# A change to a kernel

A Trainium2 kernel in raw Bass. Each change is traced through the code before it is run; then its result is given, and at the end why.

## The inputs

From the reference program:

~~~python
kernel_name = 'mk_cond_seq_d1_seqx_r4_3995c1'
~~~

The reference program's inputs, by name, type and shape:

~~~text
x: float32 [8, 512, 256]
cond_2048: float32 [8, 512]
mask_BxS_ff1: float32 [8, 512]
L0_cond_norm_w: float32 [256]
L0_cond_norm_b: float32 [256]
L0_cond_q_w: float32 [256, 256]
L0_cond_q_b: float32 [256]
L0_cond_k_w: float32 [256, 256]
L0_cond_k_b: float32 [256]
L0_cond_v_w: float32 [256, 256]
L0_cond_v_b: float32 [256]
L0_cond_emb_w: float32 [512, 512]
L0_cond_emb_b: float32 [512]
L0_cond_sb_norm_w: float32 [256]
L0_cond_sb_norm_b: float32 [256]
L0_cond_out_w: float32 [256, 256]
L0_cond_out_b: float32 [256]
~~~

## The kernel

This version passes the check below. Parts that the changes do not touch are left out, as marked.

~~~python
from contextlib import ExitStack
import concourse.bass as bass
from concourse import mybir
F32 = mybir.dt.float32
BF16 = mybir.dt.bfloat16
ALU = mybir.AluOpType
ACT = mybir.ActivationFunctionType
AXIS_X = mybir.AxisListType.X
P = 128
B, T, D = 8, 512, 256
HEADS = 16
HD = D // HEADS
TE = 512
EPS = 1e-5
MASKED = 1000000.0
CH = T // P
KD = D // P
KE = TE // P
GH = 4
NG = HEADS // GH
# ... lines 21 to 27 stand in the diff
PARTS = 3
COPIES = PARTS + 1
HALF = P // 2
ROWS_PROD = 3 * HD
ROWS_MX = PARTS + ROWS_PROD
ROW_MAX = ROWS_MX
ROWS_ALL = HALF + ROWS_MX
VW = 32
X_DMAS = 2
WEIGHT_DMAS = 2 * KD + 2 + 2
EMB_DMAS = 6
# ... lines 39 to 60 stand in the diff
def job_at(b, step):
    if step < 0:
        b, step = b - 1, step + STEPS
    at = FIRST_JOBS.get(step) if isinstance(b, int) and b == -1 else step
    if at is None or not job_exists(at, b):
        return None
    kind, i, db = JOBS[at]
    return kind, i, b + db
def late_at(b, step, place):
    table = LATE_FIRST if isinstance(b, int) and b == -1 else LATE
    if (step, place) not in table:
        return None
    at, back = table[step, place]
    if not job_exists(at, b + back):
        return None
    kind, i, db = JOBS[at]
    return kind, i, b + back + db
def turn_at(b, step):
    i = TURNS.get(step)
    if i is None or not exists(b + i // NG):
        return None
    return i % NG, b + i // NG
def exists(batch):
    return not isinstance(batch, int) or 0 <= batch < B
def job_exists(at, b):
    kind, _, db = JOBS[at]
    if isinstance(b, int) and b == B and kind in ("hturn", "outp"):
        return False
    return exists(b + db)
def wait(engine, semaphore, count):
    if not isinstance(count, int) or count > 0:
        engine.wait_ge(semaphore, count)
def wait_apart(engine, met, semaphore, count):
    if not isinstance(count, int):
        engine.wait_ge(met, 1)
    wait(engine, semaphore, count)
def attention_layer(nc, x, cond, mask, norm_w, norm_b, q_w, q_b, k_w, k_b, v_w, v_b,
                    emb_w, emb_b, sb_w, sb_b, out_w, out_b, out):
    with ExitStack() as ctx:
# ... lines 100 to 128 left out
        mask_bias = sb("mask_bias", [B, T])
        mask_rest = sb("mask_rest", [B, 2, T])
        mask_parts = sb("mask_parts", [B, PARTS, T], BF16)
# ... lines 132 to 143 left out
        qk_full = sb("qk_full", [P, T])
        qk_rest = sb("qk_rest", [P, T])
        qk_parts = sb("qk_parts", [P, PARTS, T], BF16)
        q_rows = sb("q_rows", [P, NG, GH, T], BF16)
        k_rows = sb("k_rows", [P, NG, GH, T], BF16)
        negmax = sb("negmax", [P, 2, GH * CH])
        max_parts = sb("max_parts", [GH * CH, 2, 2, P], BF16)
# ... lines 151 to 153 left out
        probs = sb("probs", [P, P_SLOTS, GH, T])
        y_t = sb("y_t", [P, T])
        y_recip = sb("y_recip", [P, CH, GH])
# ... lines 157 to 169 left out
        st_ps = [psum(f"st_ps{i}", [P, T]) for i in range(ST_BANKS)]
        mx_ps = [psum(f"mx_ps{i}", [P, 2, T]) for i in range(PAIRS)]
        pv_ps = psum("pv_ps", [P, T])
        job_ps = psum("job_ps", [P, T])
        qk_dram = nc.dram_tensor("qk_dram", (NG, COPIES, HD, 2 * GH, T), BF16, kind="Internal").ap()
        mask_dram = nc.dram_tensor("mask_dram", (B, PARTS, T), BF16, kind="Internal").ap()
# ... lines 176 to 181 left out
        mask_saved = sem("mask_saved")
        copies_saved = sem("copies_saved")
        rows_filled = [sem(f"rows_filled{i}") for i in range(NG)]
        max_filled = [sem(f"max_filled{i}") for i in range(NG)]
# ... lines 186 to 188 left out
        q_preset = sem("q_preset")
        k_preset = sem("k_preset")
# ... lines 191 to 199 left out
        setup_chain = sem("setup_chain")
# ... lines 201 to 211 left out
        turned = {k: sem(f"{k}_done") for k in ("proj", "yturn", "cturn", "xturn", "hturn", "outp", "vproj")}
        max_done = sem("max_done")
        exp_done = sem("exp_done")
        part0_ready = sem("part0_ready")
        rest_ready = sem("rest_ready")
        part1_ready = sem("part1_ready")
        part2_ready = sem("part2_ready")
        max_split = sem("max_split")
# ... lines 220 to 244 left out
        def emptied(kind, i, batch):
            if kind == "proj":
                return part0_ready, NG * batch + i + 1
            if kind == "yturn":
                return y_ready, NG * batch + i + 1
            of = {"xturn": xt_ready, "vproj": v_plain_ready, "hturn": h_lin_ready, "outp": out_ready}[kind]
# ... lines 251 to 257 stand in the diff
            if isinstance(b, int) and b == -1:
                return {7: (xt_ready, 1), 8: (mask_col_ready, 1)}.get(t)
            for back in range(t - 1, t - STEPS, -1):
                if isinstance(b, int) and b == 0 and back < 0:
                    return None
                job = job_at(b, back)
# ... lines 264 to 266 left out
        def run(engine, body, stop=B - 1):
            for b in (-1, 0, 1):
                body(b)
            with engine.Fori(2, stop) as b:
                body(b)
            for b in range(stop, B + 1):
                body(b)
        last_ps = [[mx_ps[i][:, k, :] for k in range(KD)] for i in range(2)]
# ... lines 275 to 280 stand in the diff
            def keep_warm(ps, count):
                for _ in range(count):
                    pe.matmul(ps[:, :], warm_in[:, 0:P], warm_in[:, :], start=True, stop=True)
            pe.wait_ge(warm_ready, 1)
            keep_warm(pv_ps, 8)
            pe.wait_ge(consts_ready, 1)
            pe.wait_ge(mask_loaded, 16)
# ... lines 288 to 294 stand in the diff
                    mm = pe.transpose(st_ps[1][:, k * B:(k + 1) * B], cond_silu[:, k * P:(k + 1) * P], ident[0:B, 0:B])
                mm.then_inc(cond_turned, 1)
            def embedding(m):
                if m == 0:
                    pe.wait_ge(cond_ready, 1)
                    pe.wait_ge(emb_loaded, EMB_DMAS * 16)
                    pe.wait_ge(v_plain_ready, 2)
                for k in range(KE):
                    mm = pe.matmul(job_ps[:, m * B:(m + 1) * B], w_e[:, k, m * P:(m + 1) * P], cond_t[:, k, :],
                                   start=(k == 0), stop=(k == KE - 1))
                mm.then_inc(emb_ready, 1)
            def max_quad(b, t):
                ahead = t + MAX_LEAD
                mb, step = (b, ahead) if ahead < STEPS else (b + 1, ahead - STEPS)
                if not exists(mb):
                    return
                g, c = step // CH, step % CH
                if c == 0:
                    pe.wait_ge(rows_filled[g], ROW_DMAS * 16 * (mb + 1))
                    if isinstance(mb, int) and mb == 0 and g == 0:
                        pe.wait_ge(part0_ready, 2)
                        pe.wait_ge(v_plain_ready, 1)
                for j in range(PAIRS):
                    wait(pe, max_done, PAIRS * (STEPS * mb + step - 1) + j + 1)
                    if j == 1 and turn_at(b, t):
                        turn, turn_b = turn_at(b, t)
                        pe.wait_ge(max_split, NG * turn_b + turn + 1)
                    for half in range(2):
                        base, h = HALF * half, PAIRS * half + j
                        pe.matmul(mx_ps[j][:, half, :], q_rows[base:base + ROWS_MX, g, h, c * P:(c + 1) * P],
                                  k_rows[base:base + ROWS_MX, g, h, :], start=True, stop=True,
                                  tile_position=(base, 0)).then_inc(max_ready, 1)
            def max_turn(b, t):
                if not turn_at(b, t):
                    return
                i, d = turn_at(b, t)
                pe.wait_ge(max_done, PAIRS * CH * (NG * d + i + 1))
                pe.transpose(mx_ps[1][0:GH * CH, 0, 0:P], negmax[:, i % 2, :], ident[:, :]).then_inc(turned["cturn"], 1)
            def st_unit(b, t, h):
                if not exists(b):
                    return
                g, c = t // CH, t % CH
                if c == 0 and h == 0:
                    pe.wait_ge(max_filled[g], 2 * 16 * (b + 1))
                    if isinstance(b, int) and b == 0 and g == 0:
                        pe.wait_ge(cond_ready, 1)
                        pe.wait_ge(part0_ready, NG - 1)
                u = GH * t + h
                wait(pe, exp_done, UNITS * b + u - ST_BANKS + 1)
                pe.matmul(st_ps[u % ST_BANKS][:, :], k_rows[0:ROWS_ALL, g, h, c * P:(c + 1) * P],
                          q_rows[0:ROWS_ALL, g, h, :], start=True, stop=True).then_inc(st_ready, 1)
            def pv_step(b, t):
                b, t = (b, t - 1) if t else (b - 1, STEPS - 1)
                if not exists(b):
                    return
                g, c = t // CH, t % CH
# ... lines 351 to 358 stand in the diff
                                   start=(c == 0), stop=(c == CH - 1), tile_position=(0, VW * h), skip_group_check=True)
                mm.then_inc(pv_done, 1)
            def last_rows():
                keep_warm(st_ps[0], WARM_LAST)
                for half in range(2):
                    pe.wait_ge(last_norm[half], 2)
# ... lines 365 to 369 left out
                keep_warm(st_ps[0], WARM_TAIL)
                for half in range(2):
# ... lines 372 to 374 left out
                        for k in range(KD):
                            mm = pe.matmul(last_out[half][:, c * D:(c + 1) * D], h_t[:, k, tok:tok + P], w_o[:, k, :],
                                           start=(k == 0), stop=(k == KD - 1))
                    mm.then_inc(turned["outp"], 1)
            def job(t, b):
                if not job_at(b, t):
# ... lines 381 to 387 stand in the diff
                if kind == "proj":
                    if isinstance(d, int) and d == 0 and i == 0:
                        pe.wait_ge(weights_loaded, WEIGHT_DMAS * 16)
                    pe.wait_ge(xt_ready, KD * (d + 1))
                    for k in range(KD):
                        mm = pe.matmul(ps, w_qk[:, k, i, :], x_norm_t[:, k, :], start=(k == 0), stop=(k == KD - 1))
                elif kind == "vproj":
# ... lines 395 to 400 left out
                elif kind == "xturn":
# ... lines 402 to 404 left out
                elif kind == "yturn":
# ... lines 406 to 408 left out
                elif kind == "hturn":
# ... lines 410 to 415 left out
                        tok = (2 * i + c) * P
                        for k in range(KD):
                            mm = pe.matmul(ps[:, c * D:(c + 1) * D], h_t[:, k, tok:tok + P], w_o[:, k, :],
                                           start=(k == 0), stop=(k == KD - 1))
                mm.then_inc(turned[kind], 1)
            def body(b):
# ... lines 422 to 435 stand in the diff
                        embedding(t - EMBEDDING_STEP)
                    if isinstance(b, int) and b == -1 and t in WARM_FIRST:
                        keep_warm(pv_ps, WARM_FIRST[t])
                if last_body(b):
                    last_rows()
            run(pe, body)
        @block.scalar
        def _(act):
# ... lines 444 to 446 left out
            def exp_unit(b, t, h):
                if not exists(b):
                    return
                u = GH * t + h
                if h == 0:
                    wait(act, pv_done, STEPS * b + t - P_SLOTS + 1)
                act.wait_ge(st_ready, UNITS * b + u + 1)
                act.activation(probs[:, t % P_SLOTS, h, :], st_ps[u % ST_BANKS][:, :], ACT.Exp).then_inc(exp_done, 1)
            def read_job(b, t, half):
                if not job_at(b, t):
                    return
# ... lines 458 to 463 stand in the diff
                elif kind == "hturn" and half == 1:
                    act.activation(h_lin[:, i, :], ps, ACT.Identity, bias=mod_now[:, 1, i:i + 1],
                                   scale=mod_now[:, 0, i:i + 1]).then_inc(h_lin_ready, 1)
                elif half == 1:
                    return
                elif kind == "proj":
                    act.wait_ge(turned["proj"], NG * d + i + 1)
                    wait(act, rest_ready, NG * d + i)
                    act.activation(qk_full[:, :], ps, ACT.Identity, bias=qkb_col[:, i:i + 1])
                elif kind == "xturn":
                    act.wait_ge(turned["xturn"], KD * d + i + 1)
                    wait(act, turned["proj"], NG * d)
                    act.activation(x_norm_t[:, i, :], ps, ACT.Identity, bias=nb_col[:, i:i + 1],
                                   scale=nw_col[:, i:i + 1]).then_inc(xt_ready, 1)
                elif kind == "vproj":
                    act.wait_ge(turned["vproj"], 2 * d + i + 1)
                    wait(act, v_biased_ready, NG * d)
                    act.copy(v_plain[:, 2 * i:2 * i + 2, :], ps.rearrange("p (c f) -> p c f", f=D)
                             ).then_inc(v_plain_ready, 1)
                elif kind == "hturn":
                    act.wait_ge(turned["hturn"], KD * d + i + 1)
                    act.wait_ge(mod_ready, d + 1)
# ... lines 486 to 491 stand in the diff
                if not exists(b):
                    return
                act.wait_ge(pv_done, STEPS * b + CH * (g + 1))
                wait(act, turned["yturn"], NG * b + g)
                act.copy(y_t[:, :], pv_ps[:, :]).then_inc(yt_ready, 1)
            def body(b):
                for t in range(STEPS):
                    exp_unit(b, t, 0)
                    exp_unit(b, t, 1)
                    read_job(b, t - 1, 1)
                    if t % CH == 0:
                        yt_copy(b, t)
# ... lines 504 to 509 stand in the diff
                act.wait_ge(mod_ready, B)
                act.wait_ge(h_ready, KD * (B - 1))
                for half in range(2):
                    at = half * 2 * P
                    for k in range(KD):
                        act.wait_ge(last_turned, KD * half + k + 1)
                        if k == 1:
                            act.wait_ge(last_lin, KD * half + 1)
                        act.activation(h_tanh[:, k, at:at + 2 * P], last_ps[half][k][:, 0:2 * P], ACT.Tanh,
                                       bias=mod_now[:, 1, k:k + 1], scale=mod_now[:, 0, k:k + 1]).then_inc(last_tanh, 1)
            run(act, body)
# ... lines 521 to 550 stand in the diff
                    dve.tensor_scalar(emb_t[:, m, :], job_ps[:, m * B:(m + 1) * B], eb_col[:, m:m + 1],
                                      1.0 if m < KD else 0.0, ALU.add, ALU.add).then_inc(setup_chain, 1)
                dve.wait_ge(setup_chain, 6 + 2 * KD)
                for k in range(KD):
                    dve.tensor_scalar(mod_full[:, 0, k, :], emb_t[:, k, :], sbw_col[:, k:k + 1], None, ALU.mult)
                    dve.scalar_tensor_tensor(mod_full[:, 1, k, :], emb_t[:, k, :], sbb_col[:, k:k + 1], emb_t[:, KD + k, :],
                                             ALU.mult, ALU.add).then_inc(setup_chain, 1)
                dve.wait_ge(setup_chain, 6 + 3 * KD)
                dve.tensor_scalar(mod_half[:, :, :, :], mod_full[:, :, :, :], 0.5, None, ALU.mult).then_inc(setup_done, 1)
            def max_pair(b, t, j):
                ahead = t + MAX_LEAD
                mb, step = (b, ahead) if ahead < STEPS else (b + 1, ahead - STEPS)
                if not exists(mb):
# ... lines 564 to 567 left out
                dve.wait_ge(max_ready, 2 * (PAIRS * (STEPS * mb + step) + j + 1))
# ... lines 569 to 572 left out
            def moments(raw, mv, negmean, vareps, bn, ready, d):
                dve.wait_ge(bn, CH * (2 * d + 1))
                dve.memset(spacer[:, :], 0.0)
                for c in range(CH):
                    dve.bn_aggr(mv[:, c, :], raw[:, c, :]).then_inc(bn, 1)
                dve.wait_ge(bn, CH * (2 * d + 2))
                dve.tensor_scalar(negmean[:, :], mv[:, :, 0], -1.0, None, ALU.mult)
# ... lines 580 to 586 stand in the diff
                if not turn_at(b, t):
                    return
                i, d = turn_at(b, t)
                ps, n = mx_ps[1][0:GH * CH, 0, 0:P], NG * d + i
                dve.wait_ge(turned["cturn"], n + 1)
                if not isinstance(d, int) or n >= 2:
                    lap, slot = (d, i - 2) if i >= 2 else (d - 1, i - 2 + NG)
                    dve.wait_ge(max_filled[slot], 2 * 16 * (lap + 1))
                dve.tensor_copy(max_parts[:, i % 2, 0, :], ps).then_inc(split_chain, 1)
                dve.wait_ge(split_chain, n + 1)
                dve.tensor_tensor(max_parts[:, i % 2, 1, :], ps, max_parts[:, i % 2, 0, :],
                                  ALU.subtract).then_inc(max_split, 1)
            def read_job(b, t):
# ... lines 600 to 603 left out
                if kind == "yturn":
                    by_head = ps[:, :].rearrange("p (c h w) -> p c h w", h=GH, w=VW)
                    dve.wait_ge(turned["yturn"], NG * d + i + 1)
# ... lines 607 to 610 left out
                    dve.tensor_tensor(y[:, :, i * GC:(i + 1) * GC].rearrange("p c (h l) -> p c h l", l=HD),
                                      by_head[:, :, :, 0:HD],
                                      y_recip[:, :, :].unsqueeze(3).broadcast_to((P, CH, GH, HD)),
                                      ALU.mult).then_inc(y_ready, 1)
                elif kind == "outp":
                    dve.wait_ge(turned["outp"], 2 * d + i + 1)
# ... lines 617 to 620 left out
            def late_job(b, t, place):
                if not late_at(b, t, place):
                    return
                kind, i, d = late_at(b, t, place)
                if kind == "proj":
                    n = NG * d + i
                    dve.wait_ge(rest_ready, n + 1)
                    wait(dve, copies_saved, 16 * COPIES * n)
                    dve.tensor_copy(qk_parts[:, 1, :], qk_rest[:, :]).then_inc(part1_ready, 1)
                elif kind == "hturn":
                    dve.wait_ge(h_lin_ready, KD * d + i + 1)
                    wait(dve, turned["outp"], 2 * d)
                    dve.scalar_tensor_tensor(h_t[:, i, :], h_tanh[:, i, :], 1.0, h_lin[:, i, :], ALU.add, ALU.mult
                                             ).then_inc(h_ready, 1)
            def x_stat(d, at):
                if at == 0:
                    dve.wait_ge(x_loaded, X_DMAS * 16 * (d + 1))
                    wait(dve, x_norm_ready, CH * d)
                if at < CH:
                    stats(x_in, x_stats, at, x_bn)
                else:
                    moments(x_stats, x_mv, x_negmean, x_vareps, x_bn, x_stat_ready, d)
            def y_stat(d, at):
                if at == 0:
                    dve.wait_ge(y_ready, NG * (d + 1))
                    wait(dve, y_norm_ready, CH * d)
                if at < CH:
                    stats(y, y_stats, at, y_bn)
                else:
                    moments(y_stats, y_mv, y_negmean, y_vareps, y_bn, y_stat_ready, d)
            def stats_at(b, t, place):
                first = isinstance(b, int) and b == -1
                if exists(b + 2) and not first:
                    for at in X_STAT.get((t, place), ()):
                        x_stat(b + 2, at)
                if first and (t, place) == (X_STAT_FIRST, 0):
                    for at in range(CH + 1):
                        x_stat(1, at)
                if exists(b - 1) and not last_body(b):
                    for at in Y_STAT.get((t, place), ()):
                        y_stat(b - 1, at)
            def last_stats(part):
                dve.wait_ge(y_ready, NG * (B - 1) + NG - 1 + part)
                first, stop = ((0, D - GC), (D - GC, D))[part]
                for c in range(CH):
                    dve.bn_stats(y_last_stats[:, c, part, :], y[:, c, first:stop]).then_inc(y_bn, 1)
            def last_rows():
# ... lines 668 to 676 left out
                dve.wait_ge(turned["hturn"], KD * (B - 1))
# ... lines 678 to 682 left out
                dve.wait_ge(turned["outp"], 2 * (B - 1))
                for half in range(2):
                    at = half * 2 * P
                    dve.wait_ge(last_turned, KD * half + KD)
                    for k in (1, 0):
                        if k == 0:
                            dve.wait_ge(last_tanh, KD * half + 1)
                        dve.tensor_scalar(h_lin[:, k, at:at + 2 * P], last_ps[half][k][:, 0:2 * P], mod_now[:, 0, k:k + 1],
# ... lines 691 to 693 left out
                    dve.scalar_tensor_tensor(h_t[:, :, at:at + 2 * P], h_tanh[:, :, at:at + 2 * P], 1.0,
                                             h_lin[:, :, at:at + 2 * P], ALU.add, ALU.mult).then_inc(last_h, 1)
                dve.wait_ge(res_ready, B)
                dve.wait_ge(out_saved, 2 * 16 * (B - 1))
                for half in range(2):
                    dve.wait_ge(turned["outp"], 2 * (B - 1) + half + 1)
                    dve.tensor_tensor(out_sb[:, 2 * half:2 * half + 2, :], last_out[half][:, :].rearrange("p (c f) -> p c f", f=D),
                                      x_res[:, 2 * half:2 * half + 2, :], ALU.add).then_inc(out_ready, 1)
            def body(b):
                if isinstance(b, int) and b == -1:
# ... lines 704 to 716 stand in the diff
                    late_job(b, t, 2)
                    stats_at(b, t, 2)
# ... lines 719 to 726 stand in the diff
                    last_rows()
            run(dve, body, B - 2)
        @block.gpsimd
        def _(pool):
            pool.memset(ident[:, :], 1.0).then_inc(pool_chain, 1)
            pool.memset(exponent[:, :], -0.5)
            pool.wait_ge(pool_chain, 1)
            pool.affine_select(ident[:, :], ident[:, :], pattern=[[-1, P]], compare_op=ALU.is_equal, fill=0.0,
                               base=0, channel_multiplier=1).then_inc(consts_ready, 1)
# ... lines 736 to 744 stand in the diff
                pool.wait_ge(pool_chain, 2)
                pool.memset(v_rows[:, :, :, HD:HD + 1], 1.0).then_inc(pool_chain, 1)
                pool.wait_ge(pool_chain, 3)
            def norm(src, dst, negmean, vareps, rstd, stat_ready, rstd_ready, norm_ready, d, chunks):
                pool.wait_ge(stat_ready, d + 1)
                pool.tensor_tensor(rstd[:, :], vareps[:, :], exponent[:, :], ALU.pow).then_inc(rstd_ready, 1)
# ... lines 751 to 762 left out
            def take_rest(b, i, db):
                if not exists(b + db):
                    return
                n = NG * (b + db) + i
                pool.wait_ge(part0_ready, n + 1)
                wait(pool, part1_ready, n)
                wait(pool, part2_ready, n)
                pool.tensor_tensor(qk_rest[:, :], qk_full[:, :], qk_parts[:, 0, :], ALU.subtract).then_inc(rest_ready, 1)
            def take_part2(b, i, db):
                if not exists(b + db):
                    return
                n = NG * (b + db) + i
                pool.wait_ge(part1_ready, n + 1)
                wait(pool, copies_saved, 16 * COPIES * n)
                pool.tensor_tensor(qk_parts[:, 2, :], qk_rest[:, :], qk_parts[:, 1, :], ALU.subtract).then_inc(part2_ready, 1)
            def values(b, g):
                if not exists(b):
# ... lines 780 to 788 left out
                pool.tensor_tensor(v_rows[:, :, g * GH:(g + 1) * GH, 0:HD],
                                   v_biased[:, :, :].rearrange("p c (h l) -> p c h l", l=HD),
                                   mask_now[:, :].unsqueeze(2).unsqueeze(3).broadcast_to((P, CH, GH, HD)),
                                   ALU.mult).then_inc(v_ready, 1)
            def x_norms(d, chunks):
                wait(pool, turned["xturn"], KD * d)
# ... lines 795 to 801 stand in the diff
                values(b, 3)
                if exists(b + 1):
                    if isinstance(b, int) and b == -1:
                        pool.wait_ge(mask_col_ready, 1)
                    wait_apart(pool, consts_ready, v_ready, NG * (b + 1))
                    pool.tensor_copy(mask_now[:, :], mask_col[:, :, bass.ds(b + 1, 1)].rearrange("p c b -> p (c b)")
                                     ).then_inc(now_ready, 1)
                if exists(b - 1):
                    wait(pool, turned["hturn"], KD * (b - 1))
                    if last_body(b):
                        last_norms()
                    else:
                        norm(y, y_norm, y_negmean, y_vareps, y_rstd, y_stat_ready, y_rstd_ready, y_norm_ready, b - 1, CH)
                    wait(pool, h_lin_ready, KD * (b - 1))
                    if isinstance(b, int) and b == 1:
# ... lines 817 to 824 stand in the diff
                                       ob_row[:, :].unsqueeze(1).broadcast_to((P, CH, D)), ALU.add).then_inc(res_ready, 1)
                take_rest(b, 1, 1)
                take_part2(b, 1, 1)
                if exists(b + 1):
                    pool.wait_ge(now_ready, b + 2)
                values(b + 1, 0)
                values(b + 1, 1)
                take_rest(b, 2, 1)
                take_part2(b, 2, 1)
                values(b + 1, 2)
                if exists(b + 2):
                    x_norms(b + 2, CH)
            run(pool, body, B - 2)
        @block.sync
        def _(sp):
            def load_x(d):
                for c in range(X_DMAS):
                    sp.dma_start(x_in[:, 2 * c:2 * c + 2, :], batch_of(x_dram, d)[:, 2 * c:2 * c + 2, :]).then_inc(x_loaded, 16)
            load_x(0)
            with nc.allow_non_contiguous_dma(reason="small vectors, once"):
                for dst, src in ((nb_col, norm_b), (nw_col, norm_w)):
                    sp.dma_start(dst[:, :], src.rearrange("(k p) -> p k", p=P)).then_inc(norm_loaded, 16)
                sp.dma_start(cond_in[:, :], cond[:, :]).then_inc(cond_loaded, 16)
                sp.dma_start(mask_in[:, :], mask[:, :]).then_inc(mask_loaded, 16)
                loads = [(w_qk[:, k, :, n * GC:(n + 1) * GC], w[k * P:(k + 1) * P, :].rearrange("p (g c) -> p g c", c=GC))
                         for k in range(KD) for n, w in enumerate((q_w, k_w))]
                for n, src in enumerate((q_b, k_b)):
# ... lines 852 to 855 left out
                for dst, src in loads:
                    sp.dma_start(dst, src).then_inc(weights_loaded, 16)
# ... lines 858 to 861 left out
                         (w_e[:, :, :], emb_w.rearrange("(k p) n -> p k n", p=P)),
                         (w_o[:, :, :], out_w.rearrange("(k p) n -> p k n", p=P))]
                assert len(loads) == EMB_DMAS
                for dst, src in loads:
                    sp.dma_start(dst, src).then_inc(emb_loaded, 16)
            sp.wait_ge(x_norm_ready, CH)
# ... lines 868 to 917 stand in the diff
                    sp.dma_start(x_res[:, :, :], batch_of(x_dram, b - 1)).then_inc(res_loaded, 16)
                spread(b, 3, 0, True)
                spread(b, 0, 1, False)
                if exists(b + 2) and not (isinstance(b, int) and b == -1):
# ... lines 922 to 928 stand in the diff
                        sp.dma_start(batch_of(out_dram, b - 1)[:, 2 * i:2 * i + 2, :], out_sb[:, 2 * i:2 * i + 2, :]
                                     ).then_inc(out_saved, 16)
            run(sp, body, B - 2)
            sp.wait_ge(out_saved, 2 * 16 * B)
_INS = ["x", "cond_2048", "mask_BxS_ff1", "L0_cond_norm_w", "L0_cond_norm_b", "L0_cond_q_w", "L0_cond_q_b",
        "L0_cond_k_w", "L0_cond_k_b", "L0_cond_v_w", "L0_cond_v_b", "L0_cond_emb_w", "L0_cond_emb_b",
# ... lines 935 to 950 left out
~~~

## The check

Each version is built for the chip and then run in the instruction-level simulator with its race detector on. The run must end, and the outputs must be finite and agree with the reference within bounds. A version can fail by a data race, a semaphore race, a deadlock, NaN or inf, wrong values, a read of memory that it has not written, or a refusal by the build. The simulator fills memory that was never written with NaN and refuses most reads of bytes that still belong to an earlier tile.

## Change 1, to the kernel above

~~~diff
--- before.py
+++ after.py
@@ -21,7 +21,7 @@
 GC = GH * HD
 STEPS = NG * CH
 UNITS = STEPS * GH
-MAX_LEAD = 7
+MAX_LEAD = 6
 PAIRS = GH // 2
 P_SLOTS = 4
 ST_BANKS = 2
@@ -39,22 +39,24 @@
 ROW_DMAS = 10
 TWO_ONES = 1.0 + 0x3F80 / 2 ** 23
 JOBS = [
-    ("yturn", 3, -1), ("xturn", 0, 1), ("xturn", 1, 1), ("proj", 0, 1),
-    ("hturn", 0, -1), ("vproj", 0, 1), ("yturn", 0, 0), ("proj", 1, 1),
-    ("hturn", 1, -1), ("vproj", 1, 1), ("yturn", 1, 0), ("proj", 2, 1),
-    ("yturn", 2, 0), ("outp", 0, -1), ("outp", 1, -1), ("proj", 3, 1),
+    ("proj", 3, 0), ("yturn", 3, -1), ("xturn", 0, 1), ("xturn", 1, 1),
+    ("proj", 0, 1), ("hturn", 0, -1), ("vproj", 0, 1), ("yturn", 0, 0),
+    ("proj", 1, 1), ("hturn", 1, -1), ("vproj", 1, 1), ("yturn", 1, 0),
+    ("proj", 2, 1), ("outp", 0, -1), ("outp", 1, -1), ("yturn", 2, 0),
 ]
-FIRST_JOBS = {1: 1, 2: 2, 3: 3, 5: 5, 6: 7, 7: 9, 8: 11, 15: 15}
-TURNS = {1: 1, 5: 2, 9: 3, 13: 4}
-LATE = {(2, 0): (15, -1), (5, 0): (3, 0), (7, 2): (4, 0), (9, 0): (7, 0), (10, 2): (8, 0), (13, 0): (11, 0)}
-LATE_FIRST = {(5, 0): (3, 0), (8, 0): (7, 0), (12, 0): (11, 0)}
-X_STAT = {(11, 0): (0,), (11, 2): (1,), (12, 2): (2,), (14, 2): (3,), (15, 2): (4,)}
-Y_STAT = {(2, 1): (0,), (2, 2): (1,), (3, 0): (2, 3, 4)}
-X_STAT_FIRST = 8
-TURN_OF = {3: 1, 0: 5, 1: 9, 2: 13}
+APART = (1, 3, 5, 7, 9, 11, 15)
+FIRST_JOBS = {1: 2, 2: 3, 3: 4, 5: 6, 6: 8, 7: 10, 8: 12}
+TURNS = {2: 1, 6: 2, 10: 3, 14: 4}
+TURN_OF = {3: 2, 0: 6, 1: 10, 2: 14}
+LATE = {(2, 0): (0, 0), (6, 0): (4, 0), (6, 2): (5, 0), (10, 0): (8, 0), (10, 2): (9, 0), (14, 0): (12, 0)}
+LATE_FIRST = {(8, 0): (8, 0), (14, 1): (12, 0)}
+X_STAT = {(11, 2): (0,), (12, 0): (1,), (12, 2): (2,), (13, 0): (3,), (13, 2): (4,)}
+Y_STAT = {(3, 0): (0,), (3, 2): (1,), (4, 0): (2, 3, 4)}
+X_STAT_FIRST = 5
 TURN_STEP = 4
 EMBEDDING_STEP = 11
-WARM_FIRST = {3: 4, 7: 6, 8: 2}
+WARM_FIRST = {2: 5, 8: 10}
+WARM_MASK = 12
 WARM_MAX = 5
 WARM_LAST = 18
 WARM_TAIL = 5
@@ -251,7 +253,7 @@
             return of, 2 * batch + i + 1
         first_ps = {("xturn", 0): job_ps[:, :], ("xturn", 1): mx_ps[0][:, 0, :], ("proj", 0): mx_ps[0][:, 1, :],
                     ("vproj", 0): mx_ps[1][:, 0, :], ("proj", 1): mx_ps[1][:, 1, :], ("vproj", 1): job_ps[:, :],
-                    ("proj", 2): st_ps[0][:, :], ("proj", 3): pv_ps[:, :]}
+                    ("proj", 2): st_ps[0][:, :]}
         def job_bank(kind, i, b):
             return first_ps[kind, i] if isinstance(b, int) and b == -1 else job_ps[:, :]
         def bank_freed(t, b):
@@ -275,6 +277,19 @@
         last_out = [job_ps, st_ps[1]]
         def last_body(b):
             return isinstance(b, int) and b == B
+        def copies(i, side, own, rest):
+            heads = slice(side * GH + PAIRS * own, side * GH + PAIRS * (own + 1))
+            of = qk_dram[i, rest:rest + PARTS, :, heads, :].rearrange("s l h t -> l s (h t)")
+            return of if side == 0 else of[:, ::-1]
+        def fill_rows(engine, i, half):
+            at = HALF * half + PARTS
+            for own in range(2):
+                heads = slice(PAIRS * own, PAIRS * (own + 1))
+                for side, rows in enumerate((q_rows, k_rows)):
+                    engine.dma_start(rows[at:at + ROWS_PROD, i, heads, :].rearrange("p h t -> p (h t)"),
+                                     copies(i, side, own, half != own)).then_inc(rows_filled[i], 16)
+        def max_row(g, part):
+            return q_rows[ROW_MAX + part:ROW_MAX + part + 1, g, :, :].rearrange("p h (c t) -> p (h c) t", t=P)
         block = ctx.enter_context(nc.Block())
         @block.tensor
         def _(pe):
@@ -288,7 +303,7 @@
             for c in range(CH):
                 mm = pe.transpose(st_ps[0][:, c * B:(c + 1) * B], mask_in[:, c * P:(c + 1) * P], ident[0:B, 0:B])
             mm.then_inc(mask_turned, 1)
-            keep_warm(pv_ps, 7)
+            keep_warm(pv_ps, WARM_MASK)
             def turn_cond():
                 pe.wait_ge(silu_ready, 1)
                 for k in range(KE):
@@ -351,8 +366,6 @@
                 if c == 0:
                     pe.wait_ge(v_ready, NG * b + g + 1)
                     wait(pe, yt_ready, NG * b + g)
-                    if isinstance(b, int) and b == 0 and g == 0:
-                        pe.wait_ge(part0_ready, NG)
                 pe.wait_ge(exp_done, UNITS * b + GH * (t + 1))
                 for h in range(GH):
                     mm = pe.matmul(pv_ps[VW * h:VW * (h + 1), :], v_rows[:, c, g * GH + h, :], probs[:, t % P_SLOTS, h, :],
@@ -381,7 +394,7 @@
                     return
                 kind, i, d = job_at(b, t)
                 ps, freed = job_bank(kind, i, b), bank_freed(t, b)
-                if isinstance(b, int) and b == 0 and t == 1:
+                if isinstance(b, int) and b == 0 and t == 0:
                     pe.wait_ge(setup_done, 1)
                 if freed:
                     wait(pe, *freed)
@@ -422,14 +435,17 @@
                 for t in range(STEPS):
                     st_unit(b, t, 0)
                     st_unit(b, t, 1)
-                    max_turn(b, t)
-                    pv_step(b, t)
+                    if t not in APART:
+                        max_turn(b, t)
+                        pv_step(b, t)
                     max_quad(b, t)
                     if isinstance(b, int) and b == -1 and t + MAX_LEAD >= STEPS:
                         keep_warm(pv_ps, WARM_MAX)
                     st_unit(b, t, 2)
                     st_unit(b, t, 3)
                     job(t, b)
+                    if t in APART:
+                        pv_step(b, t)
                     if isinstance(b, int) and b == -1 and t == TURN_STEP:
                         turn_cond()
                     if isinstance(b, int) and b == -1 and 0 <= t - EMBEDDING_STEP < 2 * KD:
@@ -458,6 +474,8 @@
                 kind, i, d = job_at(b, t)
                 ps = job_bank(kind, i, b if t >= 0 else b - 1)
                 if kind == "proj" and half == 1:
+                    if isinstance(d, int) and d == 0 and 0 < i < 3:
+                        fill_half(i - 1)
                     wait(act, copies_saved, 16 * COPIES * (NG * d + i))
                     act.activation(qk_parts[:, 0, :], ps, ACT.Identity,
                                    bias=qkb_col[:, i:i + 1]).then_inc(part0_ready, 1)
@@ -486,6 +504,15 @@
                     wait(act, h_ready, KD * d)
                     act.activation(h_tanh[:, i, :], ps, ACT.Tanh, bias=mod_now[:, 1, i:i + 1],
                                    scale=mod_now[:, 0, i:i + 1])
+            def fill_half(i):
+                if i == 0:
+                    act.wait_ge(q_preset, 3)
+                    act.wait_ge(k_preset, 1)
+                act.wait_ge(copies_saved, 16 * COPIES * (i + 1))
+                fill_rows(act, i, 1)
+            def place_first_max():
+                act.wait_ge(max_split, 1)
+                act.dma_start(max_row(0, 1), max_parts[:, 0, 1:2, :]).then_inc(max_filled[0], 16)
             def yt_copy(b, t):
                 n = t // CH - 1
                 b, g = (b, n) if n >= 0 else (b - 1, NG - 1)
@@ -504,6 +531,8 @@
                     exp_unit(b, t, 2)
                     exp_unit(b, t, 3)
                     read_job(b, t, 0)
+                if isinstance(b, int) and b == -1:
+                    place_first_max()
                 if last_body(b):
                     last_rows()
             def last_rows():
@@ -521,30 +550,36 @@
         @block.vector
         def _(dve):
             dve.memset(warm_in[:, :].bitcast(F32), 0.0).then_inc(warm_ready, 1)
-            dve.memset(k_rows[0:HALF + P // 4, 0:NG // 2, :, :].bitcast(F32), TWO_ONES)
+            dve.memset(k_rows[0:HALF + P // 4, 0:NG // 2, :, :].bitcast(F32), TWO_ONES).then_inc(k_preset, 1)
             def mask_rows():
                 dve.wait_ge(mask_loaded, 16)
                 dve.tensor_scalar(mask_bias[:, :], mask_in[:, :], -1.0, MASKED, ALU.add, ALU.mult).then_inc(setup_chain, 1)
+                dve.wait_ge(setup_chain, 1)
+                dve.tensor_copy(mask_parts[:, 0, :], mask_bias[:, :]).then_inc(setup_chain, 1)
                 dve.wait_ge(setup_chain, 2)
-                dve.tensor_copy(mask_parts[:, 0, :], mask_bias[:, :]).then_inc(setup_chain, 1)
+                dve.tensor_tensor(mask_rest[:, 0, :], mask_bias[:, :], mask_parts[:, 0, :], ALU.subtract).then_inc(setup_chain, 1)
                 dve.wait_ge(setup_chain, 3)
-                dve.tensor_tensor(mask_rest[:, 0, :], mask_bias[:, :], mask_parts[:, 0, :], ALU.subtract).then_inc(setup_chain, 1)
+                dve.tensor_copy(mask_parts[:, 1, :], mask_rest[:, 0, :]).then_inc(setup_chain, 1)
                 dve.wait_ge(setup_chain, 4)
-                dve.tensor_copy(mask_parts[:, 1, :], mask_rest[:, 0, :]).then_inc(setup_chain, 1)
+                dve.tensor_tensor(mask_rest[:, 1, :], mask_rest[:, 0, :], mask_parts[:, 1, :], ALU.subtract).then_inc(setup_chain, 1)
                 dve.wait_ge(setup_chain, 5)
-                dve.tensor_tensor(mask_rest[:, 1, :], mask_rest[:, 0, :], mask_parts[:, 1, :], ALU.subtract).then_inc(setup_chain, 1)
-                dve.wait_ge(setup_chain, 6)
                 dve.tensor_copy(mask_parts[:, 2, :], mask_rest[:, 1, :]).then_inc(maskp_ready, 1)
-                dve.memset(k_rows[0:HALF + P // 4, NG // 2:NG, :, :].bitcast(F32), TWO_ONES).then_inc(k_preset, 1)
             def silu_of_cond():
                 dve.wait_ge(tanh_ready, 1)
                 dve.scalar_tensor_tensor(cond_tanh[:, :], cond_tanh[:, :], 1.0, cond_in[:, :], ALU.add, ALU.mult
                                          ).then_inc(setup_chain, 1)
-                dve.wait_ge(setup_chain, 1)
+                dve.wait_ge(setup_chain, 6)
                 dve.tensor_scalar(cond_silu[:, :], cond_tanh[:, :], 0.5, None, ALU.mult).then_inc(silu_ready, 1)
                 dve.wait_ge(mask_turned, 1)
                 dve.tensor_copy(mask_col[:, :, :], st_ps[0][:, 0:CH * B].rearrange("p (c b) -> p c b", b=B)
                                 ).then_inc(mask_col_ready, 1)
+            def first_parts():
+                dve.wait_ge(part0_ready, 1)
+                dve.tensor_tensor(qk_rest[:, :], qk_full[:, :], qk_parts[:, 0, :], ALU.subtract).then_inc(rest_ready, 1)
+                dve.wait_ge(rest_ready, 1)
+                dve.tensor_copy(qk_parts[:, 1, :], qk_rest[:, :]).then_inc(part1_ready, 1)
+                dve.wait_ge(part1_ready, 1)
+                dve.tensor_tensor(qk_parts[:, 2, :], qk_rest[:, :], qk_parts[:, 1, :], ALU.subtract).then_inc(part2_ready, 1)
             def embedding():
                 dve.wait_ge(emb_ready, 2 * KD)
                 for m in range(2 * KD):
@@ -580,7 +615,7 @@
                 dve.tensor_scalar(vareps[:, :], mv[:, :, 1], EPS, None, ALU.add).then_inc(ready, 1)
             def half_norm(src, dst, negmean, rstd, rstd_ready, norm_ready, d):
                 dve.wait_ge(rstd_ready, d + 1)
-                for c in range(CH // 2, CH):
+                for c in range(1, CH):
                     dve.tensor_scalar(dst[:, c, :], src[:, c, :], negmean[:, c:c + 1], rstd[:, c:c + 1],
                                       ALU.add, ALU.mult).then_inc(norm_ready, 1)
             def split_max(b, t):
@@ -704,13 +739,18 @@
                     for at in range(CH + 1):
                         x_stat(0, at)
                     half_norm(x_in, x_norm, x_negmean, x_rstd, x_rstd_ready, x_norm_ready, 0)
+                    mask_rows()
                     silu_of_cond()
-                    mask_rows()
+                    first_parts()
+                    dve.memset(k_rows[0:HALF + P // 4, NG // 2:NG, :, :].bitcast(F32), TWO_ONES).then_inc(k_preset, 1)
                 for t in range(STEPS):
                     read_job(b, t - 1)
+                    if t == 0 and isinstance(b, int) and b == 0:
+                        embedding()
                     late_job(b, t, 0)
                     stats_at(b, t, 0)
                     split_max(b, t)
+                    late_job(b, t, 1)
                     max_pair(b, t, 0)
                     stats_at(b, t, 1)
                     max_pair(b, t, 1)
@@ -719,8 +759,6 @@
                     if t == TURN_STEP and isinstance(b, int) and b == -1:
                         dve.wait_ge(cond_turned, 1)
                         dve.tensor_copy(cond_t[:, :, :], st_ps[1][:, 0:KE * B].rearrange("p (k b) -> p k b", b=B)).then_inc(cond_ready, 1)
-                    if t == 0 and isinstance(b, int) and b == 0:
-                        embedding()
                     if last_body(b) and t < 2:
                         last_stats(t)
                 if last_body(b):
@@ -736,9 +774,10 @@
             pool.wait_ge(consts_ready, 1)
             pool.memset(q_rows[0:HALF + P // 4, :, :, :].bitcast(F32), 0.0).then_inc(q_preset, 1)
             pool.wait_ge(q_preset, 1)
-            pool.memset(q_rows[0:P // 4, :, 0:PAIRS, :].bitcast(F32), TWO_ONES).then_inc(q_preset, 1)
             def presets():
                 pool.wait_ge(x_norm_ready, CH)
+                pool.memset(q_rows[0:P // 4, :, 0:PAIRS, :].bitcast(F32), TWO_ONES).then_inc(q_preset, 1)
+                pool.wait_ge(q_preset, 2)
                 pool.memset(q_rows[HALF:HALF + P // 4, :, PAIRS:GH, :].bitcast(F32), TWO_ONES).then_inc(q_preset, 1)
                 pool.wait_ge(q_preset, 3)
                 pool.memset(v_rows[:, :, :, :], 0.0).then_inc(pool_chain, 1)
@@ -795,7 +834,7 @@
                 norm(x_in, x_norm, x_negmean, x_vareps, x_rstd, x_stat_ready, x_rstd_ready, x_norm_ready, d, chunks)
             def body(b):
                 if isinstance(b, int) and b == -1:
-                    x_norms(0, CH // 2)
+                    x_norms(0, 1)
                     presets()
                 take_rest(b, 3, 0)
                 take_part2(b, 3, 0)
@@ -817,8 +856,9 @@
                         pool.wait_ge(setup_done, 1)
                     pool.tensor_copy(mod_now[:, :, :], mod_half[:, :, :, bass.ds(b - 1, 1)].rearrange("p a k b -> p a (k b)")
                                      ).then_inc(mod_ready, 1)
-                take_rest(b, 0, 1)
-                take_part2(b, 0, 1)
+                if not (isinstance(b, int) and b == -1):
+                    take_rest(b, 0, 1)
+                    take_part2(b, 0, 1)
                 if exists(b - 1):
                     pool.wait_ge(res_loaded, 16 * b)
                     pool.tensor_tensor(x_res[:, :, :], x_res[:, :, :],
@@ -868,50 +908,44 @@
             load_x(1)
             sp.wait_ge(maskp_ready, 1)
             sp.dma_start(mask_dram[:, :, :], mask_parts[:, :, :]).then_inc(mask_saved, 16)
-            sp.wait_ge(mask_saved, 16)
-            sp.wait_ge(q_preset, 3)
-            sp.wait_ge(k_preset, 1)
             def spread(b, i, db, turns_first):
                 d, n = b + db, NG * (b + db) + i
                 def save(copy, part, ready):
                     sp.wait_ge(ready, n + 1)
                     sp.dma_start(qk_dram[i, copy].rearrange("l h t -> h l t"), qk_parts[:, part, :]
                                  ).then_inc(copies_saved, 16)
+                first = isinstance(d, int) and d == 0
                 if exists(d):
                     save(0, 0, part0_ready)
                     save(1, 0, part0_ready)
+                if turns_first:
+                    place_max(b, i)
+                if exists(d):
+                    save(2, 1, part1_ready)
+                    save(3, 2, part2_ready)
+                    if first and i == 0:
+                        sp.wait_ge(mask_saved, 16)
+                        sp.wait_ge(q_preset, 3)
+                        sp.wait_ge(k_preset, 1)
+                    if first and i == 2:
+                        sp.wait_ge(k_preset, 2)
                     for half in range(2):
                         sp.dma_start(k_rows[HALF * half:HALF * half + PARTS, i, PAIRS * half:PAIRS * (half + 1), :],
                                      mask_dram[bass.ds(d, 1)].rearrange("a s t -> (a s) t").unsqueeze(1).broadcast_to(
                                          (PARTS, PAIRS, T))).then_inc(rows_filled[i], 16)
-                    save(2, 1, part1_ready)
-                if turns_first:
-                    place_max(b, i)
-                if exists(d):
-                    save(3, 2, part2_ready)
                 if not turns_first:
                     place_max(b, i)
                 if exists(d):
                     sp.wait_ge(copies_saved, 16 * COPIES * (n + 1))
-                    for half in range(2):
-                        at = HALF * half + PARTS
-                        for own in range(2):
-                            heads = slice(PAIRS * own, PAIRS * (own + 1))
-                            for side, rows in enumerate((q_rows, k_rows)):
-                                sp.dma_start(rows[at:at + ROWS_PROD, i, heads, :].rearrange("p h t -> p (h t)"),
-                                             copies(i, side, own, half != own)).then_inc(rows_filled[i], 16)
-            def copies(i, side, own, rest):
-                heads = slice(side * GH + PAIRS * own, side * GH + PAIRS * (own + 1))
-                of = qk_dram[i, rest:rest + PARTS, :, heads, :].rearrange("s l h t -> l s (h t)")
-                return of if side == 0 else of[:, ::-1]
+                    for half in range(1 if first and i < 2 else 2):
+                        fill_rows(sp, i, half)
             def place_max(b, i):
                 if not turn_at(b, TURN_OF[i]):
                     return
                 g, d = turn_at(b, TURN_OF[i])
                 sp.wait_ge(max_split, NG * d + g + 1)
-                for part in range(2):
-                    sp.dma_start(q_rows[ROW_MAX + part:ROW_MAX + part + 1, g, :, :].rearrange("p h (c t) -> p (h c) t", t=P),
-                                 max_parts[:, g % 2, part:part + 1, :]).then_inc(max_filled[g], 16)
+                for part in range(1 if isinstance(d, int) and d == 0 and g == 0 else 2):
+                    sp.dma_start(max_row(g, part), max_parts[:, g % 2, part:part + 1, :]).then_inc(max_filled[g], 16)
             def body(b):
                 if exists(b - 1):
                     wait_apart(sp, maskp_ready, out_ready, 2 * (b - 1))
@@ -922,7 +956,7 @@
                     wait_apart(sp, maskp_ready, x_norm_ready, CH * (b + 2))
                     load_x(b + 2)
                 spread(b, 1, 1, False)
-                spread(b, 2, 1, False)
+                spread(b, 2, 1, isinstance(b, int) and b == -1)
                 for i in range(2):
                     if exists(b - 1):
                         wait_apart(sp, maskp_ready, out_ready, 2 * (b - 1) + i + 1)
~~~

### Trace

1. The diff, hunk by hunk.
- Constants: MAX_LEAD 7→6. JOBS rotates: `("proj", 3, 0)` is at step 0, yturn 3 at step 1, yturn 2 at step 15. TURNS, LATE, X_STAT and Y_STAT follow; APART is new.
- `first_ps` loses proj 3, which now uses job_ps.
- `copies`, `fill_rows`, `max_row` become shared helpers over q_rows, k_rows and qk_dram.
- PE: the warm count changes, the part0_ready wait in pv_step goes, setup_done is waited at step 0, pv_step follows the job on APART steps.
- ACT: `fill_half` (rows_filled) and `place_first_max` (max_filled[0]) issue DMAs.
- DVE: k_preset counts twice, setup_chain is renumbered, `first_parts` is new, half_norm covers chunks 1 to 3, `late_job(b, t, 1)` is added, embedding moves earlier at body 0.
- Pool: one q_preset memset moves into presets, x_norms takes 1 chunk, part 0 of body -1 is skipped.
- SP: waits move into `spread`, first fills are halved, place_max skips one part once.

2. setup_chain. mask_rows now raises it to 1, 2, 3, 4, 5, each followed by a wait of that value. silu raises it to 6 and waits 6. Embedding waits 6+4=10, then 12; the numbers agree.

3. Presets. The first k_rows memset covers groups 0 and 1 (k_preset 1), the second groups 2 and 3 (k_preset 2). SP waits 1 before group 0 and 2 before group 2; `fill_half` waits q_preset 3 and k_preset 1. Pool raises q_preset 1, 2, 3 in turn with waits. Each fill follows its memset.

4. first_parts and a possible early cycle. DVE blocks on part0_ready 1 before its loop. Does PE need the DVE loop first? xturn 0, xturn 1, proj 0 are at steps 1, 2, 3; ACT raises part0_ready at t=4. PE's turn_cond at step 4 needs silu_ready, already given by `silu_of_cond`. x_norm_ready gets 1 from Pool and 3 from DVE, which is CH=4. No cycle. Pool's take_rest for n=1 waits part1_ready 1 and part2_ready 1, so qk_rest is not overwritten early.

5. ACT fills. rows_filled[0] gets 2 mask DMAs, 4 from SP and 4 from ACT, which is ROW_DMAS=10 and the 160 that PE awaits. fill_half(0) waits copies_saved 64; the next save needs part0_ready 2, which ACT raises only after that wait, so 64 cannot be met by another save. max_filled[0] gets 16 from SP and 16 from ACT, and st_unit waits 32.

6. First turn. At b=-1, t=10..13 do max steps 0..3, max_done reaches 8, and max_turn at t=14 waits 2*4*1=8. DVE splits at t=14 before `late_job(b, t, 1)` for proj 2. SP places the max before waiting for part1_ready 3. ACT's place_first_max then sees max_split 1. This closes.

7. job_ps at body 0. bank_freed(0, 0) returns None because back=-1. Embedding results lie in job_ps until DVE reads them; `pe.wait_ge(setup_done, 1)` at t==0 covers this. DVE reaches embedding after `read_job(0, -1)`, which finds no job as FIRST_JOBS has no 15. pv_ps has no proj 3 left, so the removed part0_ready wait has nothing to protect.

8. Middle trip, body b. proj 3 of batch b at step 0; ACT raises part0_ready 4b+4 at t=1 after two exp units, which need only st units and pv steps that PE issues before job 1. The step-1 yturn 3 then finds job_ps free. DVE takes part 1 at (2, 0). x_norm_t is overwritten only after `turned["proj"]` reaches NG*d, which includes proj 3. hturn 0 at step 5 follows Y_STAT moments at (4, 0). Rows of group i are refilled only after proj i, which PE issues after the last st_unit of that group. Turn steps 2, 6, 10, 14 are outside APART.

9. Last trip, b=B=8. Which step reads the last yturn on DVE? job_at(8, 0) is proj 3 of batch 8, which does not exist, so None. job_at(8, 1) is `("yturn", 3, -1)`, batch 7. DVE calls `read_job(b, t - 1)` at the head of each t, so that yturn is read at t=2, and its `.then_inc(y_ready, 1)` brings y_ready from 31 to 32.

10. The loop tail is unchanged: `if last_body(b) and t < 2:` / `last_stats(t)`, and last_stats starts with `dve.wait_ge(y_ready, NG * (B - 1) + NG - 1 + part)`. At t=0, part 0 wants 4*7+3=31. Yturn 2 of batch 7 ran at step 15 of body 7 and is read by `read_job(8, -1)` at t=0, so 31 is met.

11. At t=1, `read_job(8, 0)` returns at once. Then last_stats(1) wants 32. The only printed increment to y_ready is DVE's own yturn read, and the one that makes 32 stands at t=2 in the same instruction stream. In the old table yturn 3 was at step 0 and was read at t=1, before this wait; the rotation moved it one step later and `t < 2` did not follow. Could another engine supply the 32nd? `emptied` counts y_ready as NG*batch+i+1, exactly one per yturn, so nothing is spare. The Trainium skill describes VectorE's queue as strict FIFO, so the t=2 instruction cannot pass the wait.

12. Lines 600 to 603, the head of read_job, are left out; the call's argument t-1 and the PE's job order fix which job it must take. run(dve, body, B - 2) ends with explicit bodies 6, 7 and 8, so last_body is reached with an int b. Nothing after the block matters: SP stops before the last output stores, at its wait for out_ready 15, which DVE never raises.

13. Weighing: the start-up rearrangement and steady loop close by their waits. The final body has a DVE wait for y_ready 32 placed ahead of DVE's own increment to 32, on every schedule. The forecast is a hang in the last body.

Verdict before the run: it deadlocks (chance of passing: 4 in 100).

### Result

The version deadlocked.

~~~text
DeadlockException: Deadlock detected!
simulate(): machine quiescent with 51 timeline(s) still parked — deadlock:
  core 0 I-2148: parked on SemWait { wait: SyncWait { sync_type: semaphore, id: 134, ant_name: Some("last_norm0"), wait_mode: sem_ge_imm, wait_value: Some(2), wait_reg: None }, receive_overhead_ns: 29 }
  core 0 I-2165: parked on DeviceAcqui
~~~

## Trying a fix

Step 11 found it. `last_norm0` at 2, semaphore 134, is PE's wait in `last_rows`, likely downstream of DVE's stopped statistics; the line for I-2165 is cut. `last_stats(1)` must follow the t=2 yturn read, so both calls move one step later.

~~~diff
--- before.py
+++ after.py
@@ -760,6 +760,6 @@
                         dve.wait_ge(cond_turned, 1)
                         dve.tensor_copy(cond_t[:, :, :], st_ps[1][:, 0:KE * B].rearrange("p (k b) -> p k b", b=B)).then_inc(cond_ready, 1)
-                    if last_body(b) and t < 2:
-                        last_stats(t)
+                    if last_body(b) and 0 < t < 3:
+                        last_stats(t - 1)
                 if last_body(b):
                     last_rows()
~~~

Part 0 now waits for 31 at t=1, after the t=0 read. Part 1 waits for 32 at t=2, after `read_job(8, 1)` has issued the last increment. No count or buffer changes, and `last_rows` still follows both parts. The remaining risk is a race or a tail fault in left-out lines that the deadlock hid; PE reaching `last_rows` weighs against an earlier blocked wait. Chance of passing: 87 in 100.

The patched version passed the check.

The pass confirms that the order in the last body was the fault; the patched version was not run on a chip. The patch cures it and keeps the rest of change 1. It gives up a little: part 0 could have stayed at t=0, where its count is already met. Calling `last_stats(1)` after the step loop, ahead of `last_rows()`, would also place it behind the read. The link to `last_norm0` rests on left-out lines, and the printed part of the message does not show DVE's wait on `y_ready`.

## Why change 1 failed

The deciding rule comes from the code: a wait whose count needs an increment that only a later instruction of the same engine's stream makes is never met. Before the change, yturn 3 at step 0 of `JOBS` put its read at the head of t=1, ahead of the second call. A chip would hang too (not run); the Trainium skill's page on debugging hangs lists unsatisfiable semaphore waits among the causes.

The trace in hindsight. The forecast of a hang in the last body was right, and steps 9 to 11 decided it. Steps 9 and 12 took the effect of `read_job` partly from its call, since its head is left out; the pass of the patched version, which changes only the two `last_stats` lines, supports that reading. Because it passes with the rest of change 1 in place, the start-up and steady-loop questions of steps 2 to 8 are settled for this check in the simulator.

To carry over. When a job table is rotated, recheck each hard-coded step bound, such as `t < 2`, that relies on where a job stood. At each such bound, check whether an increment that its wait needs comes only from a later instruction of the same engine.
